# A change to a kernel

A Trainium2 kernel in raw Bass. Each change is traced through the code before it is run; then its result is given, and at the end why.

## The inputs

From the reference program:

~~~python
kernel_name = 'mk_adaln_d1_jaxref_r8_02bd31'
~~~

The reference program's inputs, by name, type and shape:

~~~text
L0_attn_x: float32 [8, 512, 128]
L0_attn_Wq: float32 [128, 128]
L0_attn_Wk: float32 [128, 128]
L0_attn_Wv: float32 [128, 256]
L0_attn_Wg: float32 [128, 256]
L0_attn_gk_w1: float32 [128, 16]
L0_attn_gk_w2: float32 [16, 128]
L0_attn_gk_b: float32 [128]
L0_attn_Wo: float32 [256, 128]
L0_attn_rms_w: float32 [64]
L0_ffn_router_w: float32 [8, 128]
L0_ffn_w1: float32 [8, 512, 128]
L0_ffn_w2: float32 [8, 128, 512]
L0_c: float32 [8, 128]
L0_wmod: float32 [128, 768]
~~~

## The kernel

This version passes the check below. Parts that the changes do not touch are left out, as marked.

~~~python
from contextlib import ExitStack
import numpy as np
import concourse.bass as bass
from concourse import mybir
F32 = mybir.dt.float32
F32R = mybir.dt.float32r
I32, U32 = mybir.dt.int32, mybir.dt.uint32
ALU = mybir.AluOpType
ACT = mybir.ActivationFunctionType
AX = mybir.AxisListType
P = 128
B, T, D = 8, 512, 128
H, HK, HV = 4, 32, 64
DK, DV = H * HK, H * HV
LR = 16
C = T // P
SUB = 32
NS = P // SUB
E, HID = 8, 512
KH = HID // P
# ... lines 21 to 32 left out
RING = 4
NBLK = (TOP * N + E * (BT - 1)) // BT
TURN = 8
EARLY = B - 2
EB = 16
LATE = NBLK - EB
assert EB % TURN == 0 and EB * BT <= TOP * T * EARLY - E * (BT - 1) + BT - 1
TURNS = (LATE - 2) // TURN
START = 1
RW = D + 2
def build_program(nc, x, cT, wmod, wq, wk, wvg, gk_w1, gk_w2, gk_b, wo, rms_w, rwT, w1T, w2T, out):
    rows_dram = nc.dram_tensor("expert_rows", (ROWS, RW), F32, kind="Internal").ap()
    y_dram = nc.dram_tensor("expert_out", (TOP * N, D), F32, kind="Internal").ap()
    with ExitStack() as ctx:
# ... lines 47 to 53 left out
        W2 = sb("W2", [P, E, KH, D])
        Id = sb("Id", [P, P])
        X = sb("X", [P, B, C, D])
# ... lines 57 to 61 left out
        XR = [sb(f"XR{r}", [P, BH, RW]) for r in range(RING)]
# ... lines 63 to 66 left out
        G = [sb(f"G{u}", [P, KH, BT]) for u in range(2)]
        YS = [sb(f"YS{r}", [P, BH, D]) for r in range(TURN)]
# ... lines 69 to 71 left out
        Wmod = sa("Wmod", [P, MODS * D])
        CT = sa("CT", [P, B])
        Wq, Wk = sa("Wq", [P, DK]), sa("Wk", [P, DK])
        Wvg = sa("Wvg", [P, 2 * DV])
        W1k, W2k = sa("W1k", [P, LR]), sa("W2k", [LR, DK])
        Gb, NegGb = sa("Gb", [P, 1]), sa("NegGb", [P, 1])
        Wo = sa("Wo", [P, 2, D])
# ... lines 79 to 92 left out
        PickB = sa("PickB", [B, P])
        RowsAll = Wmod[0:B, 0:2 * D].rearrange("b (j d) -> b j d", j=2)
        Cols = sa("Cols", [P, 4, B])
        WoB = sa("WoB", [P, 2, D])
# ... lines 97 to 100 left out
        Xh = sa("Xh", [P, C, D])
        HT = sa("HT", [P, T])
# ... lines 103 to 106 left out
        Cum = sa("Cum", [P, C, NS, SUB])
# ... lines 108 to 110 left out
        KT = sa("KT", [P, C, NS, P])
        KE = sa("KE", [P, C, P])
        QE = sa("QE", [P, T])
        WoR = QE[:, 0:2 * D].rearrange("p (j d) -> p j d", j=2)
        QB = sa("QB", [P, H, T])
        QS = sa("QS", [P, T])
        VG = sa("VG", [P, C, DV])
        Sg = [sa(f"Sg{u}", [P, C, DV]) for u in range(2)]
        KEt = sa("KEt", [P, 3, P])
        PT = [sa(f"PT{i}", [P, H, P]) for i in range(2)]
        S = [sa(f"S{c}", [P, DV]) for c in range(3)]
        Stmp = sa("Stmp", [P, 2, DV])
        Sgn = Stmp[0:B].rearrange("p a v -> p (a v)").rearrange("p (j d) -> p j d", j=4)
        O = sa("O", [P, C, DV])
        Ms = sa("Ms", [P, 2, C * H])
        OT = sa("OT", [P, 2, T])
        Sq = OT[:].rearrange("p j t -> p (j t)").rearrange("p (c v) -> p c v", c=C)
        H2 = sa("H2", [P, C, D])
# ... lines 129 to 146 left out
        YS += [QB[:].rearrange("p h t -> p (h t)").rearrange("p (r h d) -> p r h d", h=BH, d=D)[:, r] for r in range(EB - TURN)]
        PickAll = KT[0:B].rearrange("b c i p -> b (c i p)")[:, 0:B * P].rearrange("b (k p) -> b k p", k=B)
        a_ctx.close()
        Y = sb("Y", [P, B, TOP, C, D])
        psA = [bank(f"ps{i}") for i in range(8)]
        psT, pjA, pjB, psS0, psS1, psK, psD, psO = psA
        CNT = 3 * C * E
        def is_early(j):
            return isinstance(j, int) and j < EB
        def slot_of(j, r):
            return j if is_early(j) else r
        def slot_free(eng, j, r, turn):
            if not is_early(j):
# ... lines 160 to 165 stand in the diff
            return ((psK, psS1) if is_early(j) else (psK, psT))[r % 2]
        def bank_h(j, r):
# ... lines 168 to 174 stand in the diff
                 "xhat2 xT2 h2T lg_ps lg row_id rk4 sh ex sel sel2 carry count pos_ps slot w01 slotu scat0 scat1 "
                 "w1_in w2_in w_lo cnt_ps tab_row tab_e pad_at padrow pads table decay xt_ps xt_hi xt_lo h_ps "
                 "gelu w1_b y_ps ysum ygb yfin out_dma silu_act silu_dve rk01 rows_ab oT_ps held "
                 "cnt_e cnt_sb xin0 xin1 route place2 ys ids xblk0 xblk1 xblk2 xblk3 ysc0 ysc1 ysc2 ysc3 ysc4 ysc5 ysc6 ysc7 ysc8 xin2 vg oT ").split()
        names += [f"y_in{b}" for b in range(B)]
        s = {n: sem(n) for n in names}
        def wait(eng, name, value):
            if isinstance(value, int) and value <= 0:
                return
            eng.wait_ge(s[name], value)
        block = ctx.enter_context(nc.Block())
        def last(b):
            return isinstance(b, int) and b == B - 1
        def part(piece, which):
            return lambda b, u: piece(b, u, which)
        def pipeline(eng, order, drain, blocks, **piece):
# ... lines 191 to 193 left out
            def turn(t, parity):
                for name, k in steps:
                    if not isinstance(t, int) or 0 <= t + k < B:
# ... lines 197 to 215 left out
        def block_pipeline(a, b, c):
# ... lines 217 to 222 left out
            def early(word):
                if word == "fill":
# ... lines 225 to 241 left out
        def _(sp):
            xv = x.rearrange("b (c p) d -> p b c d", p=P)
            sp.dma_start(CT[:], cT).then_inc(s["c_in"], 16)
            sp.dma_start(X[:, 0, :, :], xv[:, 0, :, :]).then_inc(s["xin0"], 16)
            sp.dma_start(Wmod[:], wmod).then_inc(s["wmod_in"], 16)
            for dst, src in ((Wq, wq), (Wk, wk), (Wvg, wvg), (W1k, gk_w1), (W2k, gk_w2), (Gb, gk_b)):
                sp.dma_start(dst[:], src).then_inc(s["proj_in"], 16)
# ... lines 249 to 251 left out
            sp.dma_start(WoR, wo).then_inc(s["attn_in"], 16)
            sp.dma_start(Rw[:], rwT).then_inc(s["attn_in"], 16)
            for j in range(2):
                sp.dma_start(RmsW[j * HV:(j + 1) * HV, :], rms_w).then_inc(s["attn_in"], 16)
# ... lines 256 to 259 left out
            def first_row(j):
                return sp.value_load(Tab[0:1, 0, j:j + 1] if isinstance(j, int) else Tab[0:1, 0, bass.ds(j, 1)], min_val=0, max_val=SPARE)
# ... lines 262 to 267 left out
            for u in range(2):
                sp.wait_ge(s[f"scat{u}"], 16 * TOP * C * EARLY // 2)
# ... lines 270 to 298 left out
        def _(pool):
            nc.gpsimd.memset(Id[:], 0.0).then_inc(s["ident_a"], 1)
            nc.gpsimd.memset(Causal[:], 1.0).then_inc(s["ident_a"], 1)
            nc.gpsimd.memset(Earlier[:], 1.0).then_inc(s["ident_a"], 1)
            nc.gpsimd.memset(Restart[:], 1.0).then_inc(s["ident_a"], 1)
            nc.gpsimd.memset(Before[:], 1.0).then_inc(s["ident_a"], 1)
            nc.gpsimd.memset(EpsC[:], EPS).then_inc(s["const"], 1)
            nc.gpsimd.memset(FromCarry[:], 1.0).then_inc(s["ident_a"], 1)
            nc.gpsimd.memset(Ones[:], 1.0).then_inc(s["const"], 1)
            pool.wait_ge(s["ident_a"], 6)
            nc.gpsimd.affine_select(out=Id[:], in_=Id[:], compare_op=ALU.not_equal, fill=1.0, base=0,
                                    pattern=[[-1, P]], channel_multiplier=1).then_inc(s["ident"], 1)
            nc.gpsimd.affine_select(out=Causal[:], in_=Causal[:], compare_op=ALU.is_ge, fill=0.0, base=0,
                                    pattern=[[1, P]], channel_multiplier=-1).then_inc(s["const"], 1)
            nc.gpsimd.affine_select(out=Earlier[:], in_=Earlier[:], compare_op=ALU.is_gt, fill=0.0, base=0,
                                    pattern=[[1, P]], channel_multiplier=-1).then_inc(s["const"], 1)
            nc.gpsimd.memset(Restart[:, :, 0:1], 0.0).then_inc(s["const"], 1)
            nc.gpsimd.memset(FromCarry[:, :, 0:1], 0.0).then_inc(s["const"], 1)
            nc.gpsimd.affine_select(out=Before[:], in_=Before[:], compare_op=ALU.is_gt, fill=0.0, base=0,
                                    pattern=[[1, E], [-1, E]], channel_multiplier=0).then_inc(s["const"], 1)
            nc.gpsimd.iota(Place[:], pattern=[[P * TOP * C, B], [C, TOP], [1, C]], base=0, channel_multiplier=TOP * C).then_inc(s["const"], 1)
            nc.gpsimd.iota(RegE[:], pattern=[[REG, E]], base=0, channel_multiplier=0,
                           allow_small_or_imprecise_dtypes=True).then_inc(s["const"], 1)
            nc.gpsimd.iota(Jn[:], pattern=[[1, NBLK]], base=0, channel_multiplier=0,
                           allow_small_or_imprecise_dtypes=True).then_inc(s["const"], 1)
            nc.gpsimd.memset(KT[:], 0.0).then_inc(s["const"], 1)
            nc.gpsimd.memset(Count[:], 0.0).then_inc(s["const"], 1)
            nc.gpsimd.memset(PadRow[:], 0.0).then_inc(s["padrow"], 1)
            pool.wait_ge(s["padrow"], 1)
            nc.gpsimd.iota(PadRow[:, :, D:D + 1].bitcast(I32), pattern=[[P, BH], [0, 1]], base=TOP * N,
                           channel_multiplier=1).then_inc(s["padrow"], 1)
            pool.wait_ge(s["attn_in"], 64)
            nc.gpsimd.tensor_tensor(Wo[:], WoR, RmsW[:].rearrange("p (o i) -> p o i", o=1).to_broadcast([P, 2, D]),
                                    ALU.mult).then_inc(s["wo_fin"], 1)
            def carry_wait():
                nc.gpsimd.tensor_tensor(PadP[:], Id[:, 0:1], Id[:, 0:1], ALU.mult).then_inc(s["held"], 1)
            def scatter(b, u):
                wait(pool, "held", b + 6 if last(b) else b + 2 if isinstance(b, int) and b == EARLY else b)
# ... lines 337 to 346 left out
            def c(j, r, turn):
                wait(pool, "held", j + B if not isinstance(j, int) or j >= 6 else j + B - 1 if j >= 2 else j + B - 2)
# ... lines 349 to 359 left out
        def _(act):
            nc.scalar.preload_act_table_set("natural_log_exp_and_others")
            act.wait_ge(s["c_in"], 16)
# ... lines 363 to 369 left out
            act.wait_ge(s["cols_ps"], 1)
            for j in range(4):
                nc.scalar.activation(Cols[:, j, :], psT[:, j * B:(j + 1) * B], ACT.Identity, bias=float(j % 2)).then_inc(s["cols"], 1)
            act.wait_ge(s["rows_all_ps"], 1)
            nc.scalar.copy(Wmod[0:B, 0:2 * D], psO[0:B, 0:2 * D]).then_inc(s["rows_all"], 1)
# ... lines 375 to 383 left out
            def transpose(b, u):
                wait(act, "cols", 4)
                wait(act, "xT1", b + 1)
                nc.scalar.activation(HT[:], psT[:], ACT.Identity, scale=Cols[:, 1, bass.ds(b, 1)],
                                     bias=Cols[:, 0, bass.ds(b, 1)]).then_inc(s["hT"], 1)
            def query(b, u):
                wait(act, "uT_ps", b + 1)
                wait(act, "g16", b)
                nc.scalar.copy(UT, pjA[0:LR, :]).then_inc(s["uT"], 1)
            def query_copy(b, u):
                wait(act, "q_ps", b + 1)
                wait(act, "qs", b)
                nc.scalar.mul(Q[:], pjB[:], float(HK ** -0.5)).then_inc(s["q_sb"], 1)
            def gates(b, u):
                wait(act, "gl_ps", b + 1)
                wait(act, "cum", b)
                wait(act, "neg_b", 1)
                nc.scalar.activation(GL[:], pjA[:], ACT.Relu, bias=NegGb[:], scale=-1.0).then_inc(s["relu"], 1)
                nc.scalar.activation(Ln1[:], pjA[:], ACT.Abs, bias=Gb[:]).then_inc(s["gl_sb"], 1)
            def keys_copy(b, u):
                wait(act, "k_ps", b + 1)
                wait(act, "ktil", (NS + 1) * b)
                nc.scalar.copy(K[:], pjB[:].rearrange("p (c t) -> p c t", c=C)).then_inc(s["k_sb"], 1)
            def log_gates(b, u):
                wait(act, "gl_sb", b + 1)
# ... lines 409 to 423 stand in the diff
                for i in range(NS):
                    wait(act, "difk", NS * b + i + 1)
                    k = KT[:, :, i, 0:SUB * (i + 1)]
                    nc.scalar.activation(k, k, ACT.Exp, scale=1.0 / GATE_NORM).then_inc(s["expk"], 1)
            def decays(b, u):
                for k in range(2):
                    wait(act, "difq", 2 * b + k + 1)
                    nc.scalar.activation(ExpQ[:, k, :], ExpQ[:, k, :], ACT.Exp, scale=1.0 / GATE_NORM).then_inc(s["expq"], 1)
            def decays_start(b, u):
                wait(act, "qs", b)
                wait(act, "s_st", 3 * b)
                nc.scalar.activation(Decay[:], Cum[:, :, NS - 1, SUB - 1], ACT.Exp, scale=1.0 / GATE_NORM).then_inc(s["decay"], 1)
# ... lines 436 to 441 left out
            def scores(b, u):
                wait(act, "ket_ps", b + 1)
                nc.scalar.copy(KEt[:], psK[:, 0:3 * P].rearrange("p (c k) -> p c k", c=3)).then_inc(s["ket"], 1)
            def output(b, u, half):
                wait(act, "o_ps", C * b + 2 * half + 2)
                wait(act, "at_ps", b)
                nc.scalar.activation(Sq[:, 2 * half:2 * half + 2, :], psO[:].rearrange("p (c v) -> p c v", c=2),
                                     ACT.Square).then_inc(s["sq"], 1)
            def rms(b, u):
                wait(act, "ms", b + 1)
                nc.scalar.activation(Ms[:, 1, :], Ms[:, 0, :], ACT.Ln, scale=1.0 / HV, bias=EpsC[:]).then_inc(s["lnms"], 1)
                wait(act, "lnms", b + 1)
# ... lines 454 to 460 stand in the diff
                                     bias=Cols[:, 2, bass.ds(b, 1)]).then_inc(s["h2T"], 1)
            def rows_back(b, u):
                wait(act, "back_ps", b + 1)
                wait(act, f"scat{u}", (b - u) * (16 * TOP * C // 2))
                h2 = bank_back(b)[:].rearrange("p (o c d) -> p o c d", o=1, c=C).to_broadcast([P, TOP, C, D])
                nc.scalar.copy(HR[u][:, :, :, 0:D], h2).then_inc(s["row_h"], 1)
                nc.scalar.copy(HR[u][:, :, :, D:D + 1].rearrange("p k c o -> p k (c o)").bitcast(I32), Place[:, b, :, :]).then_inc(s["row_id"], 1)
            def rank(b, u):
                wait(act, "sh", b + 1)
                nc.scalar.activation(Sm[:, 1, :, :], Sm[:, 0, :, :], ACT.Exp).then_inc(s["ex"], 1)
            def b(j, r, turn):
                for n in range(HB):
# ... lines 473 to 476 left out
                    nc.scalar.activation(G[r % 2][:, k, :], bank_h(j, r)[n][:].rearrange("p (k t) -> p k t", k=KB),
                                         ACT.Gelu).then_inc(s["gelu"], 1)
            def a(j, r, turn):
                wait(act, "xt_ps", j + 1)
                wait(act, "h_ps", j * HB - HB)
                nc.scalar.copy(XThi[r % 2][:], bank_x(j, r)[:, 0:BT]).then_inc(s["xt_hi"], 1)
# ... lines 483 to 490 left out
                                         scale=Ids[to][:, half, 1:2].bitcast(F32)).then_inc(s["ys"], 1)
            step, early_blocks = block_pipeline(a, b, c)
            def early(word):
                if word in ("exp", "gelu"):
                    nc.scalar.preload_act_table_set({"exp": "natural_log_exp_and_others", "gelu": "gelu_and_others"}[word])
                elif word == "fill_a":
                    a(0, 0, 0)
                    a(1, 1, 0)
                elif word == "fill_b":
                    b(0, 0, 0)
                else:
                    early_blocks(word)
# ... lines 503 to 517 stand in the diff
                     p2_transpose0=part(output_transpose, 0), p2_transpose1=part(output_transpose, 1),
                     p3_norm=norm2, p3_logits=logits, p3_rank=rank)
            run_blocks(act, step)
        @block.vector
        def _(dve):
            v = nc.vector
            dve.wait_ge(s["silu_act"], 3)
            v.scalar_tensor_tensor(SC[:, 3, :], CT[:], 0.0, SC[:, 2, :], ALU.min, ALU.subtract).then_inc(s["silu_dve"], 1)
            dve.wait_ge(s["silu_act"], 4)
            v.tensor_tensor(SilC[:], CT[:], SC[:, 3, :], ALU.mult).then_inc(s["silu_dve"], 1)
            dve.wait_ge(s["silu_dve"], 2)
            v.memset(HeadMask[:], 0.0).then_inc(s["hmask"], 1)
# ... lines 530 to 533 left out
            dve.wait_ge(s["const"], 12)
# ... lines 535 to 549 left out
            def stats1(b, u):
                dve.wait_ge(s[f"xin{b}" if isinstance(b, int) and b < 2 else "xin2"], 16)
                stats(b, 0, X[:, b, :, :], names1)
            def norm1(b, u):
                wait(dve, "xT1", b)
                norm(b, 0, X[:, b, :, :], Xh, names1)
                if isinstance(b, int) and b == 0:
# ... lines 557 to 572 left out
            def values(b, u):
# ... lines 574 to 581 left out
            def differences(b, u):
                wait(dve, "cum", b + 1)
                wait(dve, "sc_ps", C * b)
                for i in range(NS):
                    ref = Cum[:, :, i, SUB // 2 - 1:SUB // 2].to_broadcast([P, C, SUB * (i + 1)])
                    v.tensor_tensor(KT[:, :, i, 0:SUB * (i + 1)], ref,
                                    Cum[:, :, 0:i + 1, :].rearrange("p c i s -> p c (i s)"), ALU.subtract).then_inc(s["difk"], 1)
            def differences_q(b, u):
                wait(dve, "qe", b)
                wait(dve, "ktil", (NS + 1) * b)
                v.tensor_tensor(ExpQ[:, 0, :].rearrange("p (c i s) -> p (c i) s", c=C, i=NS), Cum[:].rearrange("p c i s -> p (c i) s"),
                                Cum[:, :, :, SUB // 2 - 1:SUB // 2].rearrange("p c i s -> p (c i) s").to_broadcast([P, C * NS, SUB]),
                                ALU.subtract).then_inc(s["difq"], 1)
                v.tensor_tensor(ExpQ[:, 1, :].rearrange("p (c t) -> p c t", c=C),
                                Cum[:, :, NS - 1, SUB - 1:SUB].to_broadcast([P, C, P]),
                                Cum[:].rearrange("p c i s -> p c (i s)"), ALU.subtract).then_inc(s["difq"], 1)
                if isinstance(b, int) and b == 0:
                    low_parts(3)
            def keys(b, u, refs):
                wait(dve, "k_sb", b + 1)
                for i in refs:
                    wait(dve, "expk", NS * b + i + 1)
                    k = KT[:, :, i, 0:SUB * (i + 1)]
                    v.tensor_tensor(k, k, K[:, :, 0:SUB * (i + 1)], ALU.mult).then_inc(s["ktil"], 1)
            def keys_end(b, u):
                wait(dve, "expq", 2 * b + 2)
                wait(dve, "ket_ps", b)
                v.tensor_tensor(KE[:], K[:], ExpQ[:, 1, :].rearrange("p (c t) -> p c t", c=C), ALU.mult).then_inc(s["ktil"], 1)
            hm = HeadMask[:].rearrange("p h v -> p (h v)")
            cm = Causal[:].rearrange("p (o t) -> p o t", o=1).to_broadcast([P, H, P])
            def masked(b, u, c):
                wait(dve, "sc_ps", C * b + c + 1)
                if c >= 2:
                    wait(dve, "o_ps", C * b + c - 1)
# ... lines 616 to 622 stand in the diff
                v.tensor_tensor(S[0][:], psD[:, 0:DV], hm, ALU.mult).then_inc(s["s_st"], 1)
                for c in (1, 2):
                    v.tensor_tensor(Stmp[:, c - 1, :], psD[:, DV:2 * DV] if c == 1 else psK[:, 0:DV], hm,
                                    ALU.mult).then_inc(s["s_tmp"], 1)
                for c in (1, 2):
                    wait(dve, "s_tmp", 2 * b + c)
                    wait(dve, "s_st", 3 * b + c)
                    v.scalar_tensor_tensor(S[c][:], S[c - 1][:], Decay[:, c:c + 1], Stmp[:, c - 1, :],
                                           ALU.mult, ALU.add).then_inc(s["s_st"], 1)
            def all_rows():
                dve.wait_ge(s["rows_all"], 1)
                gates, sg, ab = RowsAll, Sgn[:, 0:2, :], Sgn[:, 2:4, :]
# ... lines 635 to 637 left out
                v.scalar_tensor_tensor(ab, gates, 0.25, ab, ALU.max, ALU.max).then_inc(s["rows_mul"], 1)
                dve.wait_ge(s["rows_mul"], 1)
                v.scalar_tensor_tensor(gates, sg, -1.0, ab, ALU.add, ALU.mult).then_inc(s["rows_fin"], 1)
                dve.wait_ge(s["proj_in"], 96)
                v.tensor_scalar(NegGb[:], Gb[:], -1.0, None, ALU.mult).then_inc(s["neg_b"], 1)
            def output_gate(b, u, half):
                wait(dve, "sq", 2 * b + half + 1)
                wait(dve, "vg", C * b + C)
                wait(dve, "oT_ps", 2 * b)
                c = slice(2 * half, 2 * half + 2)
                v.tensor_tensor(O[:, c, :], psO[:].rearrange("p (c v) -> p c v", c=2), Sg[u][:, c, :], ALU.mult).then_inc(s["o_sb"], 1)
            def rms(b, u):
                wait(dve, "sq", 2 * b + 2)
                v.tensor_reduce(Ms[:, 0, :], Sq.rearrange("p c (h v) -> p (c h) v", h=H), axis=AX.X, op=ALU.add).then_inc(s["ms"], 1)
            def rms_norm(b, u):
                wait(dve, "o_sb", 2 * b + 2)
                wait(dve, "rms", b + 1)
                v.tensor_tensor(O[:].rearrange("p c (h v) -> p (c h) v", h=H), O[:].rearrange("p c (h v) -> p (c h) v", h=H),
# ... lines 656 to 664 stand in the diff
                v.tensor_tensor(X[:, b, :, :], psO[:].rearrange("p (c d) -> p c d", c=C), X[:, b, :, :], ALU.add).then_inc(s["x2"], 1)
            def queries(b, u):
                wait(dve, "wo_fin", 1)
                wait(dve, "expq", 2 * b + 1)
                wait(dve, "q_sb", b + 1)
                wait(dve, "qblk", H * b)
                v.tensor_tensor(QE[:], Q[:], ExpQ[:, 0, :], ALU.mult).then_inc(s["qe"], 1)
            def queries_start(b, u):
                wait(dve, "expb", b + 1)
                wait(dve, "o_ps", C * b)
                v.tensor_tensor(QS[:], Q[:], ExpB[:], ALU.mult).then_inc(s["qs"], 1)
            def logits_copy(b, u):
                wait(dve, "lg_ps", b + 1)
                v.tensor_copy(LG[:], psT[:, 0:C * E].rearrange("p (c e) -> p c e", c=C)).then_inc(s["lg"], 1)
            def rank(b, u):
                wait(dve, "lg", b + 1)
                wait(dve, "xT1", b + 3 if not isinstance(b, int) or b < B - 3 else B)
                mine = LG[:].rearrange("p c (e o) -> p c e o", o=1).to_broadcast([P, C, E, E])
                other = LG[:].rearrange("p c (o e) -> p c o e", o=1).to_broadcast([P, C, E, E])
# ... lines 684 to 687 left out
                bf = Before[:].rearrange("p e j -> p (e j)").rearrange("p (o n) -> p o n", o=1).to_broadcast([P, C, E * E])
# ... lines 689 to 691 left out
                v.tensor_tensor(Sm[:, 0, :, :], LG[:], R1[:, 0, :].rearrange("p (c o) -> p c o", o=1).to_broadcast([P, C, E]),
# ... lines 693 to 711 left out
            def softmax(b, u):
# ... lines 713 to 717 left out
                v.tensor_tensor(Sm[:, 3, :, :], Sm[:, 1, :, :], R1[:, 2, :].rearrange("p (c o) -> p c o", o=1).to_broadcast([P, C, E]),
# ... lines 719 to 721 left out
                flat = lambda a: a.rearrange("p c e -> p (c e)").rearrange("p (o n) -> p o n", o=1).to_broadcast([P, TOP, C * E])
# ... lines 723 to 728 left out
                v.tensor_reduce(HR[u][:, :, :, D + 1:D + 2].rearrange("p k c o -> p (k c) o"),
                                Pick[:, 0, :, :, :].rearrange("p k c e -> p (k c) e"), axis=AX.X, op=ALU.add).then_inc(s["w01"], 1)
            def slots(b, u):
                flat = lambda a: a.rearrange("p c e -> p (c e)").rearrange("p (o n) -> p o n", o=1).to_broadcast([P, TOP, C * E])
# ... lines 733 to 736 left out
                v.tensor_tensor(Sm[:, 2, :, :], psT[:, 2 * C * E:3 * C * E].rearrange("p (e c) -> p c e", c=C),
                                RegE[:].rearrange("p (o e) -> p o e", o=1).to_broadcast([P, C, E]), ALU.add).then_inc(s["slot"], 1)
                wait(dve, "slot", b + 1)
# ... lines 740 to 744 left out
                if isinstance(b, int) and b == EARLY - 1:
                    wait(dve, "cnt_e", 1)
                    v.tensor_copy(NbE[:, 0, :], psT[:, CNT:CNT + E]).then_inc(s["cnt_sb"], 1)
                    wait(dve, "cnt_sb", 1)
            chain = [0]
            def link(ins):
                chain[0] += 1
                ins.then_inc(s["table"], 1)
                dve.wait_ge(s["table"], chain[0])
            def early_table():
# ... lines 755 to 761 left out
                over = lambda a: a.rearrange("p (o e) -> p o e", o=1).to_broadcast([P, EB, E])
                jn = Jn[:, 0:EB].rearrange("p (j o) -> p j o", o=1).to_broadcast([P, EB, E])
# ... lines 764 to 772 left out
            def late_counts():
# ... lines 774 to 779 left out
                link(v.tensor_copy(Nb[:, 0, :], psT[:, CNT:CNT + E]))
# ... lines 781 to 788 left out
            def over_late(a):
                return a.rearrange("p (o e) -> p o e", o=1).to_broadcast([P, LATE, E])
            def late_experts():
                jn = Jn[:, 0:LATE].rearrange("p (j o) -> p j o", o=1).to_broadcast([P, LATE, E])
# ... lines 793 to 804 left out
            def a(j, r, turn):
                wait(dve, "h_ps", j * HB - HB)
                at = dve.value_load(Tab[0:1, 1, j:j + 1] if isinstance(j, int) else Tab[0:1, 1, bass.ds(j, 1)],
# ... lines 808 to 811 left out
                v.tensor_copy(Ids[slot_of(j, r)][:], XR[r % RING][:, :, D:RW].bitcast(U32)).then_inc(s["ids"], 1)
                wait(dve, "xt_hi", j + 1)
                v.tensor_tensor(XTlo[r % 2][:], bank_x(j, r)[:, 0:BT], XThi[r % 2][:].bitcast(F32), ALU.subtract).then_inc(s["xt_lo"], 1)
            step, early_blocks = block_pipeline(a, nothing, nothing)
            def early(word):
                if word == "table":
                    early_table()
                elif word == "table2":
                    late_counts()
                elif word == "table3":
                    late_experts()
                elif word == "table4":
                    late_rows()
# ... lines 825 to 835 stand in the diff
                     p1_stats=stats1, p1_norm=norm1, p1_loggates=values, p1_sums=sums, p1_differences=differences,
                     p1_diffq=differences_q, p1_keys01=part(keys, range(0, 2)), p1_keys23=part(keys, range(2, 4)),
                     p1_keysend=keys_end, p2_silu=scores, p2_mask0=part(masked, 0),
                     p2_mask1=part(masked, 1), p2_state=state, p2_wob=gated_wo,
                     p2_out01=part(output_gate, 0), p2_out23=part(output_gate, 1), p1_qe=queries, p1_qs=queries_start,
                     p2_mask2=part(masked, 2), p2_mask3=part(masked, 3),
                     p2_squares=rms, p2_rms=rms_norm, p2_project=project, p3_stats=stats2, p3_norm=norm2,
                     p3_logits=logits_copy, p3_rank=rank, p3_counts=counts,
                     p3_softmax=softmax, p3_slots=slots)
            run_blocks(dve, step)
            dve.wait_ge(s["sc_ps"], C * B)
            v.tensor_copy(PickAll, Id[0:B, 0:B].rearrange("b (k o) -> b k o", o=1).to_broadcast([B, B, P])).then_inc(s["pick_all"], 1)
            dve.wait_ge(s["gb_ps"], 1)
            for b in range(B):
# ... lines 850 to 852 left out
                gb = bank_gb(b).rearrange("p (o d) -> p o d", o=1).to_broadcast([P, C, D])
# ... lines 854 to 856 left out
        @block.tensor
        def _(pe):
            mm = nc.tensor.matmul
            pe.wait_ge(s["wmod_in"], 16)
            pe.wait_ge(s["silu_dve"], 2)
            for i, j in enumerate((0, 1, 3, 4)):
                ins = mm(psT[:, i * B:(i + 1) * B], Wmod[:, j * D:(j + 1) * D], SilC[:], start=True, stop=True)
            ins.then_inc(s["cols_ps"], 1)
            for i, j in enumerate((2, 5)):
                ins = mm(psO[0:B, i * D:(i + 1) * D], SilC[:], Wmod[:, j * D:(j + 1) * D], start=True, stop=True)
            ins.then_inc(s["rows_all_ps"], 1)
            pe.wait_ge(s["ident"], 1)
# ... lines 869 to 875 stand in the diff
            def query(b, u):
                pe.wait_ge(s["proj_in"], 96)
                wait(pe, "hT", b + 1)
                wait(pe, "vg", C * b)
                mm(pjA[0:LR, :], W1k[:], HT[:], start=True, stop=True).then_inc(s["uT_ps"], 1)
            def query_q(b, u):
                mm(pjB[:], Wq[:], HT[:], start=True, stop=True).then_inc(s["q_ps"], 1)
            def gates(b, u):
                wait(pe, "uT", b + 1)
                mm(pjA[:], W2k[:], UT, start=True, stop=True).then_inc(s["gl_ps"], 1)
            def gates_k(b, u):
                wait(pe, "q_sb", b + 1)
                mm(pjB[:], Wk[:], HT[:], start=True, stop=True).then_inc(s["k_ps"], 1)
            def values(b, u, c):
                if c == 0:
                    wait(pe, "gl_sb", b + 1)
# ... lines 892 to 905 stand in the diff
                    ins = mm(ps[:, :, i, :], KT[:, c, i, :], QB[:, :, t0:t0 + SUB], start=True, stop=True)
                ins.then_inc(s["sc_ps"], 1)
            def chunk(b, u, c):
                if c == 0:
                    wait(pe, "qs", b + 1)
                    wait(pe, "x2", b)
                if c == 2:
                    wait(pe, "o_sb", 2 * b + 1)
                o = psO[:, (c % 2) * DV:(c % 2 + 1) * DV]
                wait(pe, "pt", C * b + c + 1)
                if c:
                    wait(pe, "s_st", 3 * b + c)
                    mm(o, QS[:, c * P:(c + 1) * P], S[c - 1][:], start=True, stop=False, skip_group_check=True)
                for h in range(H):
                    ins = mm(o[:, h * HV:(h + 1) * HV], PT[c % 2][:, h, :], VG[:, c, h * HV:(h + 1) * HV],
                             start=(c == 0), stop=(c == 0 or h == H - 1), skip_group_check=True)
                ins.then_inc(s["o_ps"], 1)
# ... lines 923 to 942 stand in the diff
                ins.then_inc(s["ds_ps"], 1)
# ... lines 944 to 952 stand in the diff
                wait(pe, "oT", 2 * b + 2)
                wait(pe, "o_sb", 2 * b + 2)
                for c in range(C):
                    for j in range(2):
                        ins = mm(psO[:, c * P:(c + 1) * P], OT[:, j, c * P:(c + 1) * P], WoB[:, j, :],
                                 start=(j == 0), stop=(j == 1))
                ins.then_inc(s["at_ps"], 1)
            def logits(b, u):
# ... lines 961 to 967 stand in the diff
            def logits_mm(b, u):
                wait(pe, "h2T", b + 1)
                wait(pe, "attn_in", 64)
                for c in range(C):
                    ins = mm(psT[:, c * E:(c + 1) * E], H2T[:, c * P:(c + 1) * P], Rw[:], start=True, stop=True)
                ins.then_inc(s["lg_ps"], 1)
            def rows_back(b, u):
                wait(pe, "s_tmp", 2 * b + 3 if bank_back(b) is psD else 0)
                wait(pe, "lg", b + 1 if bank_back(b) is psT else 0)
                for c in range(C):
                    ins = nc.tensor.transpose(bank_back(b)[:, c * P:(c + 1) * P], H2T[:, c * P:(c + 1) * P], Id[:])
                ins.then_inc(s["back_ps"], 1)
            def rank(b, u):
                wait(pe, "row_h", b + 1 if bank_back(b) is psT else 0)
                wait(pe, "lg", b + 1)
                wait(pe, "count", b + 1)
                if isinstance(b, int) and b in (EARLY - 1, B - 1):
                    mm(psT[:, CNT:CNT + E], Ones[:], Count[:, :, C], start=True, stop=True).then_inc(s["cnt_e" if b < B - 1 else "cnt_ps"], 1)
                pos = psT[:, 2 * C * E:3 * C * E]
                mm(pos, Earlier[:], Sel[:, :, 1:], start=True, stop=False)
                mm(pos, Ones[:], Count[:, :, 0:C], start=False, stop=True).then_inc(s["pos_ps"], 1)
            def expert(j):
                at = Tab[0:1, 1, j:j + 1] if isinstance(j, int) else Tab[0:1, 1, bass.ds(j, 1)]
                return pe.value_load(at, min_val=0, max_val=E - 1)
            def a(j, r, turn):
                wait(pe, f"xblk{r % RING}", turn * (16 * TURN // RING) + 16 * (r // RING + 1))
                wait(pe, "xt_lo", j - 1)
                for half in range(BH):
                    ins = nc.tensor.transpose(bank_x(j, r)[:, half * P:(half + 1) * P], XR[r % RING][:, half, 0:D], Id[:])
                ins.then_inc(s["xt_ps"], 1)
            def b(j, r, turn):
                wait(pe, "xt_lo", j + 1)
                wait(pe, "w1_b", j + 1)
                if not is_early(j):
                    wait(pe, "gelu", (j - 1) * HB)
                for n in range(HB):
                    if is_early(j):
                        wait(pe, "gelu", (j - 1) * HB + n + 1)
                    for i in range(KB):
                        k = n * KB + i
                        o = bank_h(j, r)[n][:, i * BT:(i + 1) * BT]
                        w1 = [W1b[r % 2][:, part, k * P:(k + 1) * P] for part in range(2)]
                        mm(o, w1[0], XThi[r % 2][:], start=True, stop=False)
                        mm(o, w1[0], XTlo[r % 2][:], start=False, stop=False)
                        ins = mm(o, w1[1], XThi[r % 2][:], start=False, stop=True)
                    ins.then_inc(s["h_ps"], 1)
            def c(j, r, turn):
                e = expert(j)
                wait(pe, "ys", j * BH if is_early(j) else j * BH - BH)
                wait(pe, "gelu", j * HB + HB)
                for half in range(BH):
                    t = slice(half * P, (half + 1) * P)
                    for k in range(KH):
                        w2 = W2[:, bass.ds(e, 1), k, :].rearrange("p o d -> p (o d)")
                        ins = mm(bank_y(j, r)[:, half * D:(half + 1) * D], G[r % 2][:, k, t], w2, start=(k == 0), stop=(k == KH - 1))
                ins.then_inc(s["y_ps"], 1)
            step, early_blocks = block_pipeline(a, b, c)
            def early(word):
                if word == "fill":
                    pe.wait_ge(s["tab_e"], 1)
                    pe.wait_ge(s["w2_in"], 16)
                    pe.wait_ge(s["pt"], C * B)
                    pe.wait_ge(s["vg"], C * B)
                    pe.wait_ge(s["s_st"], 3 * B)
                    pe.wait_ge(s["s_tmp"], 2 * B)
# ... lines 1033 to 1047 stand in the diff
            pe.wait_ge(s["tab_e"], 2)
            pe.wait_ge(s["x2"], B)
            pe.wait_ge(s["oT"], 2 * B)
            run_blocks(pe, step)
            pe.wait_ge(s["pick_all"], 1)
            for b in range(B):
                ins = mm(bank_gb(b), PickAll[:, b, :], RowsAll[:, 1, :], start=True, stop=True)
            ins.then_inc(s["gb_ps"], 1)
_INS = ["x", "cT", "wmod", "wq", "wk", "wvg", "gk_w1", "gk_w2", "gk_b", "wo", "rms_w", "rwT", "w1T", "w2T"]
def kernel(**inputs):
    import concourse.bacc as bacc
    from concourse.bass_utils import run_bass_kernel_spmd
    i = {k.removeprefix("L0_"): np.asarray(v) for k, v in inputs.items()}
    laid = {
# ... lines 1062 to 1070 left out
        "wo": i["attn_Wo"].reshape(2, P, D).transpose(1, 0, 2),
# ... lines 1072 to 1074 left out
        "w2T": i["ffn_w2"].reshape(E, D, KH, P).transpose(3, 0, 2, 1).reshape(P, E, HID),
# ... lines 1076 to 1082 left out
    args.append(nc.dram_tensor("out", (B, T, D), F32, kind="ExternalOutput").ap())
# ... lines 1084 to 1086 left out
~~~

## The check

Each version is built for the chip and then run in the instruction-level simulator with its race detector on. The run must end, and the outputs must be finite and agree with the reference within bounds. A version can fail by a data race, a semaphore race, a deadlock, NaN or inf, wrong values, a read of memory that it has not written, or a refusal by the build. The simulator fills memory that was never written with NaN and refuses most reads of bytes that still belong to an earlier tile.

## Change 1, to the kernel above

~~~diff
--- before.py
+++ after.py
@@ -160,6 +160,10 @@
                 wait(eng, f"ysc{r}", (turn - EB // TURN + 1) * (16 * BH))
         def bank_gb(b):
             return (pjA, pjB)[b // 4][:, b % 4 * D:(b % 4 + 1) * D]
+        def bank_values(c):
+            return (pjA, pjB, psS0, psS1)[c]
+        def bank_out(b, j):
+            return (psS0 if last(b) else psK, psO)[j]
         def bank_back(b):
             return psT if isinstance(b, int) and b >= EARLY else psD
         def bank_x(j, r):
@@ -168,7 +172,7 @@
             return (pjA, pjB) if is_early(j) or r % 2 else (psS0, psS1)
         def bank_y(j, r):
             return psD if is_early(j) or r % 2 else psO
-        names = ("c_in wmod_in proj_in attn_in ident_a ident const silu_b cols_ps cols rows_ps rows_mul "
+        names = ("c_in wmod_in proj_in attn_in ident_a ident const silu_b cols_ps cols rows_mul "
                  "rows_fin pick_all gb_ps wo_b back_ps row_h rows_all rows_all_ps neg_b wo_fin bn1 mv1 lnv1 rstd1 xhat1 xT1 hT uT_ps uT q_ps q_sb gl_ps gl_sb k_ps k_sb vg_ps "
                  "relu ex1 ln1 g16 cum difk difq expk expq expb ktil qe hmask qblk qs ket_ps "
                  "ket sc_ps pt ds_ps s_tmp s_st o_ps o_sb sq ms lnms rms onrm at_ps x2 bn2 mv2 lnv2 rstd2 "
@@ -409,15 +413,15 @@
                 nc.scalar.activation(Ln1[:], Ln1[:], ACT.Exp, scale=-1.0).then_inc(s["ex1"], 1)
                 wait(act, "ex1", b + 1)
                 nc.scalar.activation(Ln1[:], Ln1[:], ACT.Ln, bias=1.0).then_inc(s["ln1"], 1)
+            def silu_table(b, u):
+                nc.scalar.preload_act_table_set("silu_and_others")
             def values(b, u, chunks):
-                if 0 in chunks:
-                    nc.scalar.preload_act_table_set("silu_and_others")
                 wait(act, "o_ps", C * b)
                 wait(act, "o_sb", 2 * b - 2)
                 for c in chunks:
                     wait(act, "vg_ps", C * b + c + 1)
-                    nc.scalar.copy(VG[:, c, :], (pjA, pjB)[c % 2][:, 0:DV])
-                    nc.scalar.activation(Sg[u][:, c, :], (pjA, pjB)[c % 2][:, DV:], ACT.Silu).then_inc(s["vg"], 1)
+                    nc.scalar.copy(VG[:, c, :], bank_values(c)[:, 0:DV])
+                    nc.scalar.activation(Sg[u][:, c, :], bank_values(c)[:, DV:], ACT.Silu).then_inc(s["vg"], 1)
                 if C - 1 in chunks:
                     nc.scalar.preload_act_table_set("natural_log_exp_and_others")
             def differences(b, u):
@@ -454,7 +458,7 @@
                 nc.scalar.activation(Ms[:, 1, :], Ms[:, 1, :], ACT.Exp, scale=-0.5).then_inc(s["rms"], 1)
             def output_transpose(b, u, j):
                 wait(act, "oT_ps", 2 * b + j + 1)
-                nc.scalar.copy(OT[:, j, :], ((psS0, psO) if last(b) else (psS0, psS1))[j][:]).then_inc(s["oT"], 1)
+                nc.scalar.copy(OT[:, j, :], bank_out(b, j)[:]).then_inc(s["oT"], 1)
             def logits(b, u):
                 wait(act, "xT2", b + 1)
                 nc.scalar.activation(H2T[:], psT[:], ACT.Identity, scale=Cols[:, 3, bass.ds(b, 1)],
@@ -503,15 +507,14 @@
             pipeline(act, (
                 "p2_keysT+0 p1_norm+1 p3_norm-1 p1_transpose+1 "
                 "p2_output01+0 p1_rank+1 p1_query+1 p1_gates+1 p1_keycopy+1 p1_loggates+1 "
-                "p3_logits-1 p2_output23+0 p1_values01+1 p1_values23+1 p2_rms+0 "
-                "p1_differences+1 p1_decays+1 p2_transpose0+0 p2_transpose1+0 p1_starts+1 p3_rank-1 "
-                "p1_keys+1 p3_back-1"),
-                     "p2_keysT:7 p3_norm:6 p2_output01:7 p3_logits:6 p2_output23:7 p3_back:6 "
-                     "fill_a p2_rms:7 gelu fill_b 0 p2_transpose0:7 p2_transpose1:7 1 2 exp p3_rank:6 p3_norm:7 "
+                "p3_logits-1 p2_output23+0 p1_differences+1 p1_decays+1 p1_starts+1 p1_keys+1 p2_rms+0 p1_silu+1 "
+                "p2_transpose0+0 p2_transpose1+0 p1_values01+1 p1_values23+1 p3_rank-1 p3_back-1"),
+                     "p2_keysT:7 p3_norm:6 p2_output01:7 p3_logits:6 p2_output23:7 p3_back:6 p3_rank:6 "
+                     "fill_a p2_rms:7 gelu fill_b 0 p2_transpose0:7 p2_transpose1:7 1 2 exp p3_norm:7 "
                      "gelu 3 4 p3_logits:7 5 p3_back:7 6 exp p3_rank:7 gelu 7-15", early,
                      p1_norm=norm1, p1_transpose=transpose, p1_rank=query, p1_query=query_copy, p1_gates=gates,
                      p1_keycopy=keys_copy, p1_loggates=log_gates, p1_values01=part(values, range(0, 2)),
-                     p1_values23=part(values, range(2, 4)), p1_differences=differences, p1_decays=decays,
+                     p1_values23=part(values, range(2, 4)), p1_silu=silu_table, p1_differences=differences, p1_decays=decays,
                      p1_starts=decays_start, p1_keys=keys,
                      p2_keysT=scores, p2_output01=part(output, 0),
                      p2_output23=part(output, 1), p2_rms=rms, p3_back=rows_back,
@@ -616,7 +619,7 @@
                 v.tensor_tensor(PT[c % 2][:], (psS0, psS1)[c % 2][:].rearrange("p (h t) -> p h t", h=H), cm,
                                 ALU.mult).then_inc(s["pt"], 1)
             def scores(b, u):
-                wait(dve, "rows_ps", b)
+                wait(dve, "ket_ps", b)
                 v.tensor_copy(PickB[:], Id[0:B, bass.ds(b, 1)].to_broadcast([B, P])).then_inc(s["silu_b"], 1)
             def state(b, u):
                 wait(dve, "ds_ps", b + 1)
@@ -656,9 +659,9 @@
                                 Ms[:, 1, :].rearrange("p (n o) -> p n o", o=1).to_broadcast([P, C * H, HV]), ALU.mult).then_inc(s["onrm"], 1)
             def gated_wo(b, u):
                 wait(dve, "wo_fin", 1)
-                wait(dve, "rows_ps", b + 1)
+                wait(dve, "ket", b + 1)
                 wait(dve, "at_ps", b)
-                v.tensor_tensor(WoB[:], Wo[:], psT[:, 0:D].rearrange("p (o d) -> p o d", o=1).to_broadcast([P, 2, D]),
+                v.tensor_tensor(WoB[:], Wo[:], psK[:, 3 * P:4 * P].rearrange("p (o d) -> p o d", o=1).to_broadcast([P, 2, D]),
                                 ALU.mult).then_inc(s["wo_b"], 1)
             def project(b, u):
                 wait(dve, "at_ps", b + 1)
@@ -825,11 +828,11 @@
                 else:
                     early_blocks(word)
             pipeline(dve, (
-                "p1_stats+1 p2_mask0+0 p2_wob+0 p1_norm+1 p2_mask1+0 p2_state+0 p2_out01+0 p3_norm-1 "
+                "p1_stats+1 p2_mask0+0 p1_norm+1 p2_mask1+0 p2_state+0 p2_out01+0 p3_norm-1 "
                 "p2_mask2+0 p2_mask3+0 p1_loggates+1 p1_sums+1 "
-                "p1_differences+1 p2_out23+0 p2_squares+0 p1_diffq+1 p3_logits-1 p2_rms+0 p1_keys01+1 p1_keys23+1 p1_qe+1 "
-                "p3_rank-1 p1_keysend+1 p3_counts-1 p1_qs+1 p2_project+0 p3_softmax-1 p3_slots-1 p3_stats+0 p2_silu+1"),
-                     "p2_mask0:7 p2_wob:7 p2_mask1:7 table p2_state:7 p2_out01:7 p3_norm:6 p2_mask2:7 p2_mask3:7 p2_out23:7 "
+                "p1_differences+1 p1_diffq+1 p2_out23+0 p1_qe+1 p2_squares+0 p1_keys01+1 p2_rms+0 p1_keys23+1 p2_silu+1 "
+                "p3_logits-1 p3_rank-1 p1_keysend+1 p3_counts-1 p1_qs+1 p2_project+0 p2_wob+1 p3_slots-1 p3_stats+0 p3_softmax-1"),
+                     "p2_mask0:7 p3_norm:6 p2_mask1:7 p2_state:7 p2_out01:7 p2_mask2:7 table p2_mask3:7 p2_out23:7 "
                      "p2_squares:7 p3_logits:6 p3_rank:6 fill p2_rms:7 0 p3_counts:6 1 p2_project:7 p3_stats:7 2 "
                      "p3_slots:6 p3_softmax:6 3 p3_norm:7 4 5 p3_logits:7 p3_rank:7 6 p3_counts:7 7 "
                      "p3_slots:7 p3_softmax:7 8 table2 9 table3 10 table4 11-15", early,
@@ -869,7 +872,9 @@
             pe.wait_ge(s["cols"], 4)
             def transpose(b, u):
                 wait(pe, "xhat1", C * b + C)
-                wait(pe, "wo_b", b)
+                wait(pe, "slot", b - 1)
+                if isinstance(b, int) and b == EARLY + 1:
+                    wait(pe, "cnt_sb", 1)
                 for c in range(C):
                     ins = nc.tensor.transpose(psT[:, c * P:(c + 1) * P], Xh[:, c, :], Id[:])
                 ins.then_inc(s["xT1"], 1)
@@ -892,14 +897,14 @@
                 elif c == 1:
                     wait(pe, "k_sb", b + 1)
                 else:
-                    wait(pe, "vg", C * b + c - 1)
-                mm((pjA, pjB)[c % 2][:], HT[:, c * P:(c + 1) * P], Wvg[:], start=True, stop=True).then_inc(s["vg_ps"], 1)
+                    wait(pe, "pt", C * b + c - 3)
+                mm(bank_values(c)[:], HT[:, c * P:(c + 1) * P], Wvg[:], start=True, stop=True).then_inc(s["vg_ps"], 1)
             def score(b, u, c):
                 if c >= 2:
                     wait(pe, "pt", C * b + c - 1)
                 else:
                     wait(pe, "qblk", H * b + H)
-                    wait(pe, "oT", 2 * b)
+                    wait(pe, "vg", C * b + C)
                 ps = (psS0, psS1)[c % 2][:].rearrange("p (h i t) -> p h i t", h=H, i=NS)
                 for i in range(NS):
                     t0 = c * P + i * SUB
@@ -923,20 +928,18 @@
             def scores(b, u):
                 wait(pe, "ktil", (NS + 1) * b + NS + 1)
                 wait(pe, "s_tmp", 2 * b)
+                wait(pe, "oT", 2 * b)
+                pe.wait_ge(s["rows_fin"], 1)
+                wait(pe, "silu_b", b + 1)
+                mm(psK[:, 3 * P:4 * P], PickB[:], RowsAll[:, 0, :], start=True, stop=True)
                 for c in range(3):
                     ins = nc.tensor.transpose(psK[:, c * P:(c + 1) * P], KE[:, c, :], Id[:])
                 ins.then_inc(s["ket_ps"], 1)
-            def modulation(b, u):
-                pe.wait_ge(s["rows_fin"], 1)
-                wait(pe, "silu_b", b + 1)
-                wait(pe, "slot", b - 1)
-                if isinstance(b, int) and b == EARLY + 1:
-                    wait(pe, "cnt_sb", 1)
-                mm(psT[:, 0:D], PickB[:], RowsAll[:, 0, :], start=True, stop=True).then_inc(s["rows_ps"], 1)
             def state(b, u):
                 wait(pe, "ket", b + 1)
                 wait(pe, "vg", C * b + C)
                 wait(pe, "row_h", b - 1)
+                wait(pe, "wo_b", b + 1)
                 for c in range(3):
                     ds = psD[:, c * DV:(c + 1) * DV] if c < 2 else psK[:, 0:DV]
                     ins = mm(ds, KEt[:, c, :], VG[:, c, 0:DV], start=True, stop=True)
@@ -944,9 +947,10 @@
             def output_transpose(b, u):
                 wait(pe, "onrm", b + 1)
                 wait(pe, "pt", C * b + C)
-                for j, ps in enumerate((psS0, psO) if last(b) else (psS0, psS1)):
+                wait(pe, "s_tmp", 2 * b + 2)
+                for j in range(2):
                     for c in range(C):
-                        ins = nc.tensor.transpose(ps[:, c * P:(c + 1) * P], O[:, c, j * P:(j + 1) * P], Id[:])
+                        ins = nc.tensor.transpose(bank_out(b, j)[:, c * P:(c + 1) * P], O[:, c, j * P:(j + 1) * P], Id[:])
                     ins.then_inc(s["oT_ps"], 1)
             def project(b, u):
                 wait(pe, "wo_b", b + 1)
@@ -961,7 +965,6 @@
                 wait(pe, "xhat2", C * b + C)
                 if not isinstance(b, int) or b < B - 2:
                     wait(pe, "hT", b + 3)
-                wait(pe, "wo_b", b + 2 if not isinstance(b, int) or b < B - 1 else B)
                 for c in range(C):
                     ins = nc.tensor.transpose(psT[:, c * P:(c + 1) * P], H2[:, c, :], Id[:])
                 ins.then_inc(s["xT2"], 1)
@@ -1033,15 +1036,14 @@
                 early_blocks(word)
             pipeline(pe, (
                 "p1_transpose+1 p2_chunk1+0 p1_rank+1 p1_query+1 p1_gates+1 p1_keys+1 p3_transpose-1 p2_score2+0 "
-                "p2_score3+0 p2_chunk2+0 p2_chunk3+0 p3_logits-1 p1_values0+1 p1_values1+1 "
-                "p1_values2+1 p1_values3+1 p3_back-1 p2_transpose+0 p2_project+0 p2_keysT+1 p3_rank-1 "
-                "p2_score0+1 p2_score1+1 p2_rows+1 p2_state+1 p2_chunk0+1"),
-                     "p2_chunk1:7 p3_transpose:6 p2_score2:7 p2_score3:7 p2_chunk2:7 p2_chunk3:7 p3_logits:6 p3_back:6 fill 0 "
+                "p2_score3+0 p2_chunk2+0 p2_chunk3+0 p3_logits-1 p1_values0+1 p1_values1+1 p1_values2+1 p1_values3+1 "
+                "p3_back-1 p2_transpose+0 p2_project+0 p2_score0+1 p2_score1+1 p2_keysT+1 p3_rank-1 p2_state+1 p2_chunk0+1"),
+                     "p2_chunk1:7 p2_score2:7 p2_score3:7 p2_chunk2:7 p3_transpose:6 p2_chunk3:7 p3_logits:6 p3_back:6 fill 0 "
                      "p2_transpose:7 1 p3_rank:6 p2_project:7 2 3 p3_transpose:7 4 p3_logits:7 5 p3_back:7 6 p3_rank:7 7-15", early,
                      p1_transpose=transpose, p1_rank=query, p1_query=query_q, p1_gates=gates, p1_keys=gates_k,
                      p1_values0=part(values, 0), p1_values1=part(values, 1), p1_values2=part(values, 2),
                      p1_values3=part(values, 3), p2_keysT=scores, p2_score0=part(score, 0), p2_score1=part(score, 1),
-                     p2_rows=modulation, p2_state=state, p2_chunk0=part(chunk, 0), p2_chunk1=part(chunk, 1),
+                     p2_state=state, p2_chunk0=part(chunk, 0), p2_chunk1=part(chunk, 1),
                      p2_score2=part(score, 2), p2_score3=part(score, 3), p2_chunk2=part(chunk, 2),
                      p2_chunk3=part(chunk, 3), p2_transpose=output_transpose, p2_project=project,
                      p3_transpose=logits, p3_logits=logits_mm, p3_back=rows_back, p3_rank=rank)
~~~

### Trace

1. The diff, hunk by hunk.
- Helpers: `bank_values(c)` gives pjA, pjB, psS0, psS1. `bank_out(b, j)` gives psK (psS0 for the last tile) and psO.
- Names: semaphore `rows_ps` is removed.
- ACT `silu_table`/`values`: the table preload becomes its own piece, and the reads go to four banks.
- ACT `output_transpose`: reads `bank_out`.
- ACT order: values come after p2_rms and p2_transpose; the drain is changed.
- DVE `scores`: waits `ket_ps` b before rewriting PickB.
- DVE `gated_wo`: waits `ket` b+1 and reads psK columns 384 to 511.
- DVE order: p2_wob moves to +1, and several pieces move.
- PE `transpose`: `wo_b` b is replaced by `slot` b-1, plus `cnt_sb` at b == EARLY+1.
- PE `values`/`score`: new `pt` and `vg` waits.
- PE `scores`: absorbs the PickB matmul into psK; `modulation` is removed; `state` waits `wo_b` b+1.
- PE `output_transpose`: waits `s_tmp` 2b+2 and writes `bank_out`.
- PE `logits`: loses its `wo_b` wait.
- PE order: score0/score1 come before keysT, and p2_rows is gone.

2. Value banks. `values(b, 2)` writes psS0 after `pt` C*b-1. For b=1 that is 3, so masked(0,2) has read psS0. `values(b, 3)` waits `pt` 4, so masked(0,3) has read psS1. For b=0 the thresholds are -1 and 0 and are skipped, and the banks are fresh. For b=7 they are 27 and 28. `score` 0 and 1 then wait `vg` C*b+4, after ACT has read all four banks. The `vg` increment sits on the Silu, issued after the copy on an in-order engine. This closes.

3. psK. `scores(b)` writes columns 384:512 by matmul and 0:384 by transposes. Its waits are `ktil` 5b+5, `s_tmp` 2b (state(b-1) has read psK), `oT` 2b (ACT has read `bank_out(b-1, 0)`), `rows_fin` 1, and `silu_b` b+1. Can `state(b)`'s write to psK[0:DV] meet DVE's read of columns 384:512 in the same bank? `wait(pe, "wo_b", b + 1)` orders them. Can ACT's KEt copy meet the WoB read in that bank? `wait(dve, "ket", b + 1)` orders them. Both operands are legal: the DVE op has one PSUM input and writes SBUF.

4. The accumulate bits in psK. The modulation matmul and the transposes are single complete writes, and nothing adds onto them later. Clearing the bank's bits does no harm.

5. PickB. DVE `scores(b)` rewrites it after `ket_ps` b, which follows the matmul that read it for tile b-1. PE matmuls complete in order, so the last transpose's increment covers it.

6. psO and psK in `output_transpose(b)`. `onrm` b+1 follows output_gate and Square, which read psO. `s_tmp` 2b+2 follows the psK read of `state(b)`. For the last tile psS0 is free after `pt` 32.

7. PE `transpose` now carries `wait(pe, "slot", b - 1)`. Where does it sit in the turn? The order begins `p1_transpose+1`, so turn t transposes tile t+1. `p3_rank-1` is much later and handles tile t-1. The offset rule is visible in `0 <= t + k < B`. The drain lists `p2_chunk1:7` beside `p3_rank:6`, which gives the same offsets.

8. Value of `slot`. The printed increment is one per tile in DVE `slots(b)`, followed by `wait(dve, "slot", b + 1)`. So tile k leaves `slot` at k+1.
- Turn -1: `transpose(0)`, threshold -1, skipped.
- Turn 0: `transpose(1)`, threshold 0, skipped.
- Turn 1: `transpose(2)`, threshold 1. This needs `slots(0)`.

9. Can `slots(0)` run before `transpose(2)`? On DVE, `p3_rank-1` precedes `p3_slots-1`, and both are in turn 1 for tile 0. DVE `rank(0)` has `wait(dve, "xT1", b + 3 ...)`, which is `xT1` >= 3. `xT1` rises once per `transpose`, so 3 needs `transpose(2)`. Hence `transpose(2)` waits for `slots(0)`, `slots(0)` stands behind `rank(0)`, and `rank(0)` waits for `transpose(2)`. All three links are printed lines.

10. A second path gives the same cycle. `slots(0)` reads psT[2CE:3CE], which PE `rank(0)` writes in turn 1, behind `transpose(2)` on PE's queue. PE `logits(0)` also waits `hT` 3, which again places `transpose(2)` before the p3 work of tile 0. The removed `modulation(b)` held this `slot` b-1 wait at the end of turn b-1, after `p3_rank` of tile b-2. There it was satisfiable; at the head of the same turn it is not.

11. Might an earlier increment meet threshold 1? The only printed increment of `slot` is the Sm[:, 2] add in `slots`. The body of `pipeline` is left out, but the `xT1` wait in `rank` does not depend on it beyond the piece order. A middle trip is the same: turn 4 has `transpose(5)` waiting for `slot` 4, which is tile 3, while `rank(3)` waits for `xT1` 6. For b=7, `cnt_sb` likewise comes from `slots(5)`, which sits behind `rank(5)`, and that waits for `xT1` 8 (B).

12. Remaining places, briefly. Does `logits(b)` without `wo_b` meet a psT reader? The modulation row has left psT, so there is no WoB reader there. `gated_wo(b)` runs at the end of turn b-1 with `at_ps` b, set by `project(b-1)` earlier in that turn. `state(b)` on PE waits for it with nothing circular: keysT comes before state, and ACT `p2_keysT+0` opens turn b after turn b-1's work. ACT's turn b-1 tail, `p3_rank-1 p3_back-1`, needs DVE `rank` and PE `back`, which come earlier, and the `scat` counts of earlier tiles. The drain's early words rely partly on lines left out, so nothing is claimed for them.

13. Weighing. The bank moves in steps 2 to 6 are ordered by printed waits. The `slot` wait at the head of `transpose` closes a PE–DVE cycle at tile 2 on every schedule, before any output is stored. No race was found ahead of it. The forecast is that PE stops at `transpose(2)`, DVE never gets past `rank(0)`, and the run does not end.

Verdict before the run: it deadlocks (chance of passing: 4 in 100).

### Result

The version failed with a data race.

~~~text
RaceCondition: Single-core race (core 0)
READ(KT) without proper synchronization with prior op WRITE(KT) which is DVE instruction #43, but this READ is only synchronized with DVE instructions through #42.
Prior Instruction I-2458 : DVE TensorTensor wait:S[expk]>=1 out=[dt.float32@KT_set:[[2048, 128], [512, 4], [1, 32]]] in=[dt.float32@KT_set:[[2048, 128], [512, 4], [1, 32]], dt.float32@K_set:[[512, 128], [128, 4], [1, 32]]] op=AluOpType.mult  update:S[ktil]++1
Current Instruction I-4517 :  PE Matmult wait:S[vg]>=4 out=[dt.float32@ps3_set:[[512, 128], [128, 4], [1, 32]]] in=[dt.float32@QB_set:[[2048, 128], [512, 4], [1, 32]], dt.float32@KT_set:[[2048, 128], [1, 128]]] start_tensor_calc=True stop_tensor_calc=True tile_size=(128, 128) tile_position=(0, 0) 
~~~

## Trying a fix

The message names PE's READ(KT), writing ps3 (psS0), in `score`. The wait `vg` >= 4 makes it `score(0, u, 0)`. The prior write is DVE #43, a `keys` multiply that increments `ktil`; the read is ordered only through #42. `scores` waits `ktil` 5b+5 and used to precede `score`; the new PE order put `p2_score0+1 p2_score1+1` ahead of `p2_keysT+1`. `score` needs all four multiplies, `ktil` 5b+4, which keeps the new order. The same slip, a wait that changed place, sits at `slot`, as trace steps 8 to 11 found. `transpose(b)` runs before `slots(b-2)` and can demand only `slots(b-3)`, so `slot` b-2. `cnt_sb` belongs to the next psT writer after `slots(EARLY - 1)`: `logits(EARLY)`, which with `slot` b regains what its lost `wo_b` wait carried.

~~~diff
--- before.py
+++ after.py
@@ -873,7 +873,5 @@
             def transpose(b, u):
                 wait(pe, "xhat1", C * b + C)
-                wait(pe, "slot", b - 1)
-                if isinstance(b, int) and b == EARLY + 1:
-                    wait(pe, "cnt_sb", 1)
+                wait(pe, "slot", b - 2)
                 for c in range(C):
                     ins = nc.tensor.transpose(psT[:, c * P:(c + 1) * P], Xh[:, c, :], Id[:])
@@ -905,4 +903,5 @@
                 else:
                     wait(pe, "qblk", H * b + H)
+                    wait(pe, "ktil", (NS + 1) * b + NS)
                     wait(pe, "vg", C * b + C)
                 ps = (psS0, psS1)[c % 2][:].rearrange("p (h i t) -> p h i t", h=H, i=NS)
@@ -964,4 +963,7 @@
             def logits(b, u):
                 wait(pe, "xhat2", C * b + C)
+                wait(pe, "slot", b)
+                if isinstance(b, int) and b == EARLY:
+                    wait(pe, "cnt_sb", 1)
                 if not isinstance(b, int) or b < B - 2:
                     wait(pe, "hT", b + 3)
~~~

`keys` for tile b needs no score of tile b, so the `ktil` wait can be met before `p2_score0`. `transpose(b)` now asks for `slots(b-3)`, one turn earlier, and `logits(b)` for `slots(b-1)`, also one turn earlier or earlier in the drain. No cycle shows in the printed orders. The risk is a second lost ordering in left-out lines, such as the ACT writes of QB or the drain's fill. That risk is moderate, so passing is likelier than not. Chance of passing: 77 in 100.

The patched version passed the check.

The pass confirms the three edits together, none tested alone and none run on a chip. The `ktil` wait cures the race: the first score of a tile now starts only after all four `keys` multiplies of that tile. The lowered threshold in `transpose` and the moved `cnt_sb` wait remove the printed cycle. For b below `EARLY` the `slot` wait in `logits` adds nothing: `hT` b+3 already follows `transpose(b+2)`, which waits `slot` b.

## Why change 1 failed

A read on another engine needs a wait, direct or through a chain of waits, that can be met only after the write is done; the rule comes from the message and the code. Two things protected `KT` before: `scores` stood ahead of the scores on PE, and DVE issued both key pieces before `p1_qe+1`, so that `qblk` likely followed them (its increment is left out). The change removed both.

A second rule decides the `slot` wait: a wait may ask only for work that does not itself stand behind the waiting piece.

The Trainium skill's architecture page says engines run in parallel and are ordered only by semaphores, so a chip could read `KT` before or during the multiply and form wrong scores (not run).

The trace in hindsight. Step 1 recorded that "score0/score1 come before keysT", and no later step followed it. Step 2 checked `score` only for PSUM banks. Step 3 quoted `ktil` 5b+5 inside `scores` without asking which other piece had relied on it. The new DVE order, with `p1_qe+1` before `p1_keys01+1`, shows the other half of the gap in printed lines. Step 13's "No race was found ahead of it" therefore rested on an unmade check.

The cycle of steps 8 to 11 still follows from the printed waits: `transpose(2)` needs `slot` 1, and DVE `rank(0)` needs `xT1` 3. No run showed it, because the race at tile 0 is met earlier. The patched version does not have it: with the threshold at b-2, `transpose(2)` no longer waits on `slot` (its `xhat1` wait stays), and the `slot` wait of `transpose(3)` needs only `slots(0)` of the turn before.

To carry over. When a piece is moved ahead of another on the same queue, list the waits the second one held and check each operand of the moved piece, in SBUF and in PSUM, against them. Do the same on the producer's queue, where a swapped order can remove the indirect cover of another semaphore.
